# A change to a kernel

A Trainium2 kernel in raw Bass. Each change is traced through the code before it is run; then its result is given, and at the end why.

## The inputs

From the reference program:

~~~python
kernel_name = 'mk_xattn_ffn_d1_seqx_r4_2a7713'
~~~

The reference program's inputs, by name, type and shape:

~~~text
x: float32 [2, 1024, 256]
ctx_1024: float32 [2, 64, 256]
L0_xattn_W1: float32 [256, 256]
L0_xattn_b1: float32 [256]
L0_xattn_W2: float32 [256, 256]
L0_xattn_b2: float32 [256]
L0_xattn_gamma: float32 [256]
L0_xattn_beta: float32 [256]
L0_ffn_Wr: float32 [8, 256]
L0_ffn_W1: float32 [8, 1024, 256]
L0_ffn_W2: float32 [8, 256, 512]
~~~

## The kernel

This version passes the check below. Parts that the changes do not touch are left out, as marked.

~~~python
import concourse.bass as bass
# ... lines 2 to 8 stand in the diff
    P = 128
    N, D = x.shape
    B, U, _ = ctx_kv.shape
    E, _, F2 = eW1.shape
    F = F2 // 2
    KD = D // P
    KF = F // P
    T = N // P
    G = 4
    NG = T // G
    TH = T // B
    TOPK = 2
    Q32 = TOPK * T
    NS = TOPK * T + E - 1
# ... lines 23 to 26 left out
    xT_v = xT.rearrange("(k p) n -> p k n", p=P)
    out_v = out[0:N, :].rearrange("(t p) c -> p t c", p=P)
    flat_v = flat_dram.rearrange("(t p) c -> p t c", p=P)
    w1_v = eW1.rearrange("e (k p) f -> p e k f", p=P)
    w2_v = eW2.rearrange("e (k p) c -> p e k c", p=P)
    ctx = ExitStack()
    with ctx:
        def sb(name, shape, dt=f32):
# ... lines 35 to 54 stand in the diff
        aw2 = sb("aw2", [P, KD, D])
# ... lines 56 to 64 stand in the diff
        betaB = sb("betaB", [P, D])
        ident = sb("ident", [P, P])
        zero = sb("zero", [P, D])
# ... lines 68 to 85 left out
        prio = sb("prio", [P, E])
        tri = sb("tri", [P, P], bf16)
        onesb = sb("onesb", [P, P], bf16)
        first0 = sb("first0", [P, E, T])
        ones8 = sb("ones8", [P, E])
        iota_s = sb("iota_s", [P, NS])
        iota_p = sb("iota_p", [P, P])
        pairv = sb("pairv", [P, Q32])
        pcol = sb("pcol", [P, 2])
        eid = sb("eid", [1, NS], i32)
        slotw = sb("slotw", [P, NS])
# ... lines 97 to 146 stand in the diff
        psO = [bank[4], bank[5]]
        psT = [bank[6], bank[7]]
        psG, psV, psY = [bank[0], bank[1]], [bank[2], bank[3]], [bank[4], bank[5]]
        psX, psA = bank[6], bank[7]
        psC, psR = bank[2], bank[3]
# ... lines 152 to 159 stand in the diff
        k_stats, k_mean, k_cent, kT_tr, kT_ok = sem("k_stats"), sem("k_mean"), sem("k_cent"), sem("kT_tr"), sem("kT_ok")
        w1g_ok, b1_mm, b1_ok, bb_d, bb_ok = sem("w1g_ok"), sem("b1_mm"), sem("b1_ok"), sem("bb_d"), sem("bb_ok")
        stats_d = [sem(f"stats_d{n}") for n in range(4)]
        mv_ok = [sem(f"mv_ok{n}") for n in range(4)]
        ve_ok = [sem(f"ve_ok{n}") for n in range(4)]
        rstd_ok = [sem(f"rstd_ok{n}") for n in range(4)]
        mr_ok = [sem(f"mr_ok{n}") for n in range(4)]
        nmr_ok = [sem(f"nmr_ok{n}") for n in range(4)]
        r16_ok, q_ok = sem("r16_ok"), sem("q_ok")
        score_mm, mx_ok, nb_ok, exp_ok = sem("score_mm"), sem("mx_ok"), sem("nb_ok"), sem("exp_ok")
        pT_tr, pT_ok, pv_mm, rz_ok, z_ok = sem("pT_tr"), sem("pT_ok"), sem("pv_mm"), sem("rz_ok"), sem("z_ok")
        n_ok, nT_tr, nT_ok, h_mm, h_ok, f_mm = sem("n_ok"), sem("nT_tr"), sem("nT_ok"), sem("h_mm"), sem("h_ok"), sem("f_mm")
        ng_ok, u_ok, xb_ok, v_ok, x1_ok = sem("ng_ok"), sem("u_ok"), sem("xb_ok"), sem("v_ok"), sem("x1_ok")
        flat_ok, fT_tr, fT_ok, lg_mm, lg_ok = sem("flat_ok"), sem("fT_tr"), sem("fT_ok"), sem("lg_mm"), sem("lg_ok")
# ... lines 174 to 223 stand in the diff
            nc.gpsimd.memset(ident[:], 0.0).then_inc(ident0, 1)
            nc.gpsimd.memset(wr[:], 0.0).then_inc(wr0, 1)
            pool.wait_ge(ident0, 1)
            nc.gpsimd.affine_select(out=ident[:], in_=ident[:], compare_op=ALU.not_equal, fill=1.0, base=0,
                                    pattern=[[-1, P]], channel_multiplier=1).then_inc(ident_ok, 1)
            nc.gpsimd.memset(mhalf[:], -0.5).then_inc(cst_tmp, 1)
            nc.gpsimd.memset(cscale[:], SCALE).then_inc(cst_tmp, 1)
# ... lines 231 to 236 left out
            def norm(n, g):
                ts = slice(G * g, G * g + G)
                pool.wait_ge(mv_ok[n], G * g + G)
                nc.gpsimd.tensor_tensor(ve[:, n, ts, :], mv[:, n, :, :], epsr[:, 1 if n in (1, 2) else 0, :, :],
                                        ALU.add).then_inc(ve_ok[n], 1)
                pool.wait_ge(ve_ok[n], g + 1)
                nc.gpsimd.tensor_tensor(rstd[:, n, ts], ve[:, n, ts, 1], mhalf[:], ALU.pow).then_inc(rstd_ok[n], 1)
                if n == 2:
                    return
                pool.wait_ge(rstd_ok[n], g + 1)
                nc.gpsimd.tensor_tensor(mr[:, n, ts], ve[:, n, ts, 0], rstd[:, n, ts], ALU.mult).then_inc(mr_ok[n], 1)
                if n == 0:
                    nc.gpsimd.tensor_tensor(r16[:, ts], rstd[:, n, ts], cscale[:], ALU.mult).then_inc(r16_ok, 1)
                pool.wait_ge(mr_ok[n], g + 1)
                nc.gpsimd.tensor_tensor(nmr[:, n, ts], mr[:, n, ts], cneg[:], ALU.mult).then_inc(nmr_ok[n], 1)
            def gamma_n(g):
                for j in range(G):
                    r = G * (g % 2) + j
                    pool.wait_ge(n_ok, G * g + j + 1)
                    nc.gpsimd.tensor_tensor(zn[:, r, :], nf[:, r, :], gammaB[:], ALU.mult).then_inc(ng_ok, 1)
            def x_beta(g):
# ... lines 258 to 297 stand in the diff
                                    ALU.mult).then_inc(slotsw_ok, 1)
# ... lines 299 to 305 stand in the diff
                nc.gpsimd.indirect_dma_start(X[:, s % NX, :], None, flat_dram[:, :],
                                             bass.IndirectOffsetOnAxis(gi[:, s:s + 1], 0)).then_inc(gathered[s % NX], 16)
            for s in range(NX - 1):
                gather(s)
            for s in range(NS):
                if s + NX - 1 < NS:
# ... lines 312 to 319 left out
        def _(act):
# ... lines 321 to 329 left out
            def exponentials(g):
# ... lines 331 to 334 left out
                for j in range(G):
                    t = G * g + j
                    nc.scalar.activation(prob[:, j, :], psS[:, j * B * U + b * U:j * B * U + (b + 1) * U], ACT.Exp,
                                         scale=r16[:, t:t + 1], bias=nb[:, t:t + 1],
                                         accum_out=zsum[:, t:t + 1]).then_inc(exp_ok, 1)
            def take_prob_t(g):
                act.wait_ge(pT_tr, g + 1)
                if g > 0:
# ... lines 343 to 348 stand in the diff
                normalise(1, zn, G * (g % 2), nf, G * (g % 2), g, n_ok)
            def take_n_t(g):
# ... lines 351 to 365 left out
            def expert_rows(g):
                act.wait_ge(nT_tr, g + 1)
                act.wait_ge(ng_ok, G * g + G)
                normalise(3, xs, G * g, nf, G * (g % 2), g, flat_ok)
            def take_f_t(g):
                act.wait_ge(fT_tr, g + 1)
                if g + 1 < NG:
                    act.wait_ge(h_mm, KD * (g + 2))
                else:
# ... lines 375 to 380 stand in the diff
            exponentials(0)
            for i in range(NG + 2):
                if 1 <= i <= NG:
# ... lines 384 to 391 stand in the diff
                    expert_rows(i - 2)
                    take_f_t(i - 2)
                if i < NG:
# ... lines 395 to 413 stand in the diff
                    act.wait_ge(scattered, 16 * (s - 1))
                nc.scalar.activation(Y[:, b, :], psY[b][:, 0:D], ACT.Copy, scale=slotw[:, bass.ds(s, 1)]).then_inc(Y_ok, 1)
            take_xt(0, 0, True)
# ... lines 417 to 438 stand in the diff
            dve.wait_ge(kv_in, 16)
            for b in range(B):
                nc.vector.bn_stats(kst[:, b, :], kv[:, b, :]).then_inc(k_stats, 1)
            dve.wait_ge(k_stats, B)
            for b in range(B):
# ... lines 444 to 457 left out
            def maxima(g):
                ts, b = slice(G * g, G * g + G), g // (NG // B)
                dve.wait_ge(score_mm, g + 1)
                sc = psS[:, :].rearrange("p (t u) -> p t u", t=G)[:, :, b * U:(b + 1) * U]
                nc.vector.reduce_max(mx[:, ts], sc, AX.X).then_inc(mx_ok, 1)
                dve.wait_ge(mx_ok, g + 1)
                dve.wait_ge(r16_ok, g + 1)
                nc.vector.scalar_tensor_tensor(out=nb[:, ts], in0=mx[:, ts], scalar=-1.0, in1=r16[:, ts],
                                               op0=ALU.mult, op1=ALU.mult).then_inc(nb_ok, 1)
# ... lines 467 to 493 left out
            def after_attention(g):
# ... lines 495 to 500 left out
                for t in range(G * g, G * g + G):
                    nc.vector.scalar_tensor_tensor(out=xs[:, t, :], in0=qu[:, t, :], scalar=rstd[:, 2, t:t + 1],
                                                   in1=xs[:, t, :], op0=ALU.mult, op1=ALU.add).then_inc(x1_ok, 1)
                dve.wait_ge(x1_ok, G * g + G)
                norm_stats(3, g, xs, G * g)
            def take_logits(g):
# ... lines 507 to 521 stand in the diff
                nc.vector.tensor_copy(bbp[:, a, :], bb[:, a, :]).then_inc(bb_ok if a == 2 else bb_d, 1)
# ... lines 523 to 528 stand in the diff
                if i >= 3:
                    take_logits(i - 3)
                if i < NG:
                    attended(i)
                if 1 <= i <= NG:
# ... lines 534 to 541 stand in the diff
                ins.then_inc(step, 1)
                dve.wait_ge(step, n[0])
            v = nc.vector
# ... lines 545 to 553 stand in the diff
                link(v.reduce_max(m12[:, c, :], src[:], AX.X))
                link(v.tensor_tensor(pick[:], src[:], bc(m12[:, c, :, None], TE), ALU.is_ge))
                link(v.tensor_tensor(pick[:], pick[:], prioB, ALU.mult))
                link(v.reduce_max(pmax[:, c, :], pick[:], AX.X))
                link(v.tensor_tensor(oh[:, c, :, :], bc(pmax[:, c, :, None], TE), prioB, ALU.is_equal))
# ... lines 559 to 582 left out
            link(v.reduce_sum(pos[:].rearrange("p (c t) -> p c t", c=TOPK), rsel[:], AX.X))
            link(v.tensor_copy(posi[:], pos[:]))
            v.tensor_scalar(hii[:], posi[:], P.bit_length() - 1, None, ALU.logical_shift_right).then_inc(step, 1)
            n[0] += 1
            link(v.tensor_scalar(loi[:], posi[:], P - 1, None, ALU.bitwise_and))
            v.tensor_copy(hif[:], hii[:]).then_inc(step, 1)
# ... lines 589 to 603 stand in the diff
            v.tensor_scalar(padg[:], sval, 0.5, pcol[:, 0:1], ALU.is_lt, ALU.mult).then_inc(step, 1)
            n[0] += 3
            link(v.tensor_scalar(pads[:], sval, 0.5, pcol[:, 1:2], ALU.is_lt, ALU.mult))
            link(v.tensor_tensor(stok[:], sk[:], sval, ALU.add))
            v.scalar_tensor_tensor(out=gi[:], in0=padg[:], scalar=-1.0, in1=stok[:], op0=ALU.add, op1=ALU.add).then_inc(step, 1)
            n[0] += 1
            link(v.scalar_tensor_tensor(out=si[:], in0=pads[:], scalar=-1.0, in1=stok[:], op0=ALU.add, op1=ALU.add))
            v.engine_nop().then_inc(route_ok, 1)
            def product(s, b, early=False):
                dve.wait_ge(val_mm, s + 1)
                dve.wait_ge(silu_ok, s + 1)
# ... lines 615 to 636 stand in the diff
            pe.wait_ge(k_cent, B)
            for k in range(KD):
                for b in range(B):
                    c = (k * B + b) * U
                    last = nc.tensor.transpose(psT[0][:, c:c + U], kc[:, b, k * P:(k + 1) * P], ident[0:U, 0:U])
            last.then_inc(kT_tr, 1)
            def scores(g):
                pe.wait_ge(xT_in[g], 16)
                if g == 0:
                    pe.wait_ge(kT_ok, 1)
# ... lines 647 to 655 stand in the diff
                pe.wait_ge(exp_ok, G * g + G)
                if g > 0:
                    pe.wait_ge(pT_ok, g)
                for j in range(G):
                    last = nc.tensor.transpose(psPT[0:U, j * P:(j + 1) * P], prob[:, j, :], ident[:])
                last.then_inc(pT_tr, 1)
            def pv(g):
                pe.wait_ge(pT_ok, g + 1)
                for j in range(G):
# ... lines 665 to 669 left out
                    last = nc.tensor.matmul(psO[j // 2][:, (j % 2) * D:(j % 2 + 1) * D], probT[:, j * P:(j + 1) * P],
# ... lines 671 to 673 left out
            def rows_t(g, tr):
                for k in range(KD):
                    for j in range(G):
                        last = nc.tensor.transpose(psT[k][:, j * P:(j + 1) * P], nf[:, G * (g % 2) + j, k * P:(k + 1) * P],
# ... lines 678 to 686 left out
            def ffn_up(g):
# ... lines 688 to 691 left out
                for m in range(KD):
# ... lines 693 to 696 left out
                    for k in range(KD):
                        last = nc.tensor.matmul(psH[m][:], aw1g[:, k, m * P:(m + 1) * P], nT[:, k, :],
                                                start=(k == 0), stop=(k == KD - 1))
                    last.then_inc(h_mm, 1)
# ... lines 701 to 706 stand in the diff
                    if j % 2 == 0:
# ... lines 708 to 714 left out
                    last = nc.tensor.matmul(o, ones3[:], bb3[:], start=False, stop=True)
# ... lines 716 to 763 left out
            nc.tensor.matmul(psC[:, 0:T * E], tri[:], both[:], start=True, stop=True)
            nc.tensor.matmul(psC[:, T * E:2 * T * E], onesb[:], both[:], start=True, stop=True).then_inc(count_mm, 1)
            pe.wait_ge(slots_ok, 1)
# ... lines 767 to 816 stand in the diff
                gate(s, b, e)
                act_t(s - 1, 1 - b)
                val(s, b, e)
                if n is not None:
# ... lines 821 to 847 left out
def kernel(x, ctx_1024, L0_xattn_W1, L0_xattn_b1, L0_xattn_W2, L0_xattn_b2, L0_xattn_gamma, L0_xattn_beta,
# ... lines 849 to 854 left out
    Bb, R, D = x.shape
    N = Bb * R
# ... lines 857 to 874 left out
    flat_dram = nc.dram_tensor("flat_rows", (N, D), mybir.dt.float32, kind="Internal").ap()
# ... lines 876 to 879 left out
~~~

## The check

Each version is built for the chip and then run in the instruction-level simulator with its race detector on. The run must end, and the outputs must be finite and agree with the reference within bounds. A version can fail by a data race, a semaphore race, a deadlock, NaN or inf, wrong values, a read of memory that it has not written, or a refusal by the build. The simulator fills memory that was never written with NaN and refuses most reads of bytes that still belong to an earlier tile.

## Change 1, to the kernel above

~~~diff
--- before.py
+++ after.py
@@ -2,7 +2,7 @@
 from concourse import mybir
 from contextlib import ExitStack
 def xattn_then_sparse_experts(nc, x, xT, ctx_kv, aW1, aW2, vec_cols, b2, gamma, beta, WrT, eW1, eW2, flat_dram, out):
-    f32, bf16, i32 = mybir.dt.float32, mybir.dt.bfloat16, mybir.dt.int32
+    f32, f32r, bf16, i32 = mybir.dt.float32, mybir.dt.float32r, mybir.dt.bfloat16, mybir.dt.int32
     ACT = mybir.ActivationFunctionType
     ALU = mybir.AluOpType
     AX = mybir.AxisListType
@@ -35,20 +35,27 @@
             return ctx.enter_context(nc.sbuf_tensor(name, shape, dt))
         def sem(name):
             return ctx.enter_context(nc.semaphore(name))
-        W1 = sb("expert_w1", [P, E, KD, F2])
-        W2 = sb("expert_w2", [P, E, KF, D])
-        xs = sb("xs", [P, T, D])
-        qu = sb("qu", [P, T, D])
+        W1h = sb("expert_w1_high", [P, E, KD, F2], f32r)
+        W2h = sb("expert_w2_high", [P, E, KF, D], f32r)
+        late = sb("late", [P, (E * KD * F2 + E * KF * D) // 2])
+        W1l = late[:, 0:E * KD * F2 // 2].bitcast(bf16).rearrange("p (e k f) -> p e k f", e=E, k=KD)
+        W2l = late[:, E * KD * F2 // 2:].bitcast(bf16).rearrange("p (e k c) -> p e k c", e=E, k=KF)
+        xs = late[:, 2 * T * D:3 * T * D].rearrange("p (t c) -> p t c", t=T)
+        qu = late[:, T * D:2 * T * D].rearrange("p (t c) -> p t c", t=T)
         zn = sb("zn", [P, 2 * G, D])
-        nf = sb("nf", [P, 2 * G, D])
-        xt_area = sb("xt_area", [P, KD * N])
-        xTs = xt_area[:, :].rearrange("p (k n) -> p k n", k=KD)
-        nT = sb("nT", [P, KD, G * P])
-        hT = sb("hT", [P, KD, G * P])
+        work = sb("work", [P, 2 * KD * G * P + 2 * G * D])
+        nT = work[:, 0:KD * G * P].rearrange("p (k n) -> p k n", k=KD)
+        hT = work[:, KD * G * P:2 * KD * G * P].rearrange("p (k n) -> p k n", k=KD)
+        nf = work[:, 2 * KD * G * P:].rearrange("p (t c) -> p t c", c=D)
+        xt_area = sb("xt_area", [P, 2 * KD * G * P])
+        xTs = xt_area[:, :].rearrange("p (g k n) -> p g k n", g=2, k=KD)
         prob = sb("prob", [P, G, U])
         probT = sb("probT", [U, G * P])
         kv = sb("kv", [U, B, D])
-        kc = sb("kc", [U, B, D])
+        kc = work[0:U, 0:B * D].rearrange("p (b c) -> p b c", b=B)
+        rows = work[0:1, 2 * D:4 * D].rearrange("p (a c) -> p a c", a=2)
+        bb = work[0:1, 4 * D:7 * D].rearrange("p (a c) -> p a c", a=3)
+        bbp = work[0:1, 7 * D:9 * D - D // 2].bitcast(bf16).rearrange("p (a c) -> p a c", a=3)
         kT = sb("kT", [P, KD, B * U])
         aw1 = sb("aw1", [P, KD, D])
         aw1g = sb("aw1g", [P, KD, D])
@@ -56,9 +63,6 @@
         wr = sb("wr", [P, KD, P])
         cols = sb("cols", [P, 3, KD])
         b1f = sb("b1f", [P, KD])
-        rows = sb("rows", [1, 2, D])
-        bb = sb("bb", [1, 3, D])
-        bbp = sb("bbp", [1, 3, D], bf16)
         bb3 = sb("bb3", [3, D], bf16)
         ones3 = sb("ones3", [3, P], bf16)
         gammaB = sb("gammaB", [P, D])
@@ -97,50 +101,84 @@
         gi = sb("gi", [P, NS], i32)
         si = sb("si", [P, NS], i32)
         both = sb("both", [P, T * E], bf16)
-        free = {"zn": 0, "nf": 0}
+        free = [0]
         zn_flat = zn[:, :, :].rearrange("p t c -> p (t c)")
-        nf_flat = nf[:, :, :].rearrange("p t c -> p (t c)")
-        def scratch(where, *dims):
+        def scratch(*dims):
             size = 1
             for d in dims:
                 size *= d
-            src = zn_flat if where == "zn" else nf_flat
-            ap = src[:, free[where]:free[where] + size]
-            free[where] += size
+            ap = zn_flat[:, free[0]:free[0] + size]
+            free[0] += size
             names = "abc"[:len(dims)]
             if len(dims) == 1:
                 return ap
             return ap.rearrange(f"p ({' '.join(names)}) -> p {' '.join(names)}", **dict(zip(names, dims)))
         lg = sb("lg", [P, T, E])
-        lg2, pick = scratch("zn", T, E), scratch("zn", T, E)
-        oh = scratch("zn", TOPK, T * E).rearrange("p c (t e) -> p c t e", t=T)
-        rsel = scratch("nf", TOPK, T * E).rearrange("p c (t e) -> p c t e", t=T)
-        totE, incl, excl = scratch("zn", E, T), scratch("zn", E, T), scratch("zn", E, T)
-        base, rank = scratch("zn", T, E), scratch("zn", T, E)
-        m12, pmax = scratch("zn", TOPK, T), scratch("zn", TOPK, T)
-        dm, ex, den = scratch("zn", T), scratch("zn", T), scratch("zn", T)
-        pos, hif, lof = scratch("zn", Q32), scratch("zn", Q32), scratch("zn", Q32)
-        posi, hii, loi = (scratch("zn", Q32).bitcast(i32) for _ in range(3))
-        ntf, ends, starts = scratch("nf", E), scratch("nf", E), scratch("nf", E)
-        tp, nti = scratch("nf", E).bitcast(i32), scratch("nf", E).bitcast(i32)
-        ge = scratch("nf", NS, E)[0:1]
-        eidf = scratch("nf", NS)[0:1]
-        sk, stok, padg, pads = (scratch("nf", NS) for _ in range(4))
-        assert free["zn"] <= 2 * G * D and free["nf"] <= 2 * G * D
-        ohlo = xt_area[:, :].rearrange("p (q n) -> p q n", q=Q32)
-        slots = qu[:, :, :].rearrange("p t c -> p (t c)")[:, 0:Q32 * 3 * NS].rearrange(
+        lg2, pick = scratch(T, E), scratch(T, E)
+        oh = scratch(TOPK, T * E).rearrange("p c (t e) -> p c t e", t=T)
+        rsel = scratch(TOPK, T * E).rearrange("p c (t e) -> p c t e", t=T)
+        totE, incl, excl = scratch(E, T), scratch(E, T), scratch(E, T)
+        base, rank = scratch(T, E), scratch(T, E)
+        m12, pmax = scratch(TOPK, T), scratch(TOPK, T)
+        dm, ex, den = scratch(T), scratch(T), scratch(T)
+        pos, hif, lof = scratch(Q32), scratch(Q32), scratch(Q32)
+        posi, hii, loi = (scratch(Q32).bitcast(i32) for _ in range(3))
+        ntf, ends, starts = scratch(E), scratch(E), scratch(E)
+        tp, nti = scratch(E).bitcast(i32), scratch(E).bitcast(i32)
+        ge = probT[0:1, 0:NS * E].rearrange("p (s e) -> p s e", e=E)
+        eidf = probT[0:1, NS * E:NS * E + NS]
+        sk, stok, padg, pads = (scratch(NS) for _ in range(4))
+        assert free[0] <= 2 * G * D and NS * (E + 1) <= G * P
+        NO = 16
+        ohlo = xt_area[:, :].rearrange("p (q n) -> p q n", q=NO)
+        slots = work[:, 0:Q32 * 3 * NS].rearrange(
             "p (q a s) -> p q a s", q=Q32, a=3)
-        at = [0]
-        def area(n):
-            at[0] += n
-            return xt_area[:, at[0] - n:at[0]]
+        at = [0, 0]
+        def area(i, n):
+            at[i] += n
+            return (work, xt_area)[i][:, at[i] - n:at[i]]
         NX = 4
         X = zn_flat[:, 0:NX * D].rearrange("p (b c) -> p b c", b=NX)
-        XT = area(2 * D).rearrange("p (b k n) -> p b k n", b=2, k=KD)
-        S = area(2 * F).rearrange("p (b f) -> p b f", b=2)
-        A = area(2 * F).rearrange("p (b f) -> p b f", b=2)
-        AT = area(F).rearrange("p (k n) -> p k n", k=KF)
-        Y = area(2 * D).rearrange("p (b c) -> p b c", b=2)
+        XTb = area(0, D).bitcast(bf16).rearrange("p (b k n) -> p b k n", b=2, k=KD)
+        S = area(0, 2 * F).rearrange("p (b f) -> p b f", b=2)
+        A = area(0, 2 * F).rearrange("p (b f) -> p b f", b=2)
+        Y = area(1, 2 * D).rearrange("p (b c) -> p b c", b=2)
+        ATb = area(1, F // 2).bitcast(bf16).rearrange("p (k n) -> p k n", k=KF)
+        chunks, frees = [], []
+        def w1_chunks(e, free_at):
+            for k in range(KD):
+                chunks.append((w1_v[:, e, k, :], W1h[:, e, k, :], W1l[:, e, k, :]))
+                frees.append(free_at)
+        def w2_chunk(e, free_at):
+            chunks.append((w2_v[:, e, :, :], W2h[:, e, :, :].rearrange("p k c -> p (k c)"),
+                           W2l[:, e, :, :].rearrange("p k c -> p (k c)")))
+            frees.append(free_at)
+        for e in range(E // 2):
+            w1_chunks(e, None)
+        for g in range(NG):
+            w1_chunks(E // 2 + g, ("qu", g))
+            if g > 0:
+                w2_chunk(2 * g - 2, ("xs", g - 1))
+                w2_chunk(2 * g - 1, ("xs", g - 1))
+        w2_chunk(E - 2, ("xs", NG - 1))
+        w2_chunk(E - 1, ("xs", NG - 1))
+        NC = len(chunks)
+        EARLY = 2 * (NG + 1)
+        DVE_CHUNKS = (11, 13, 15, 17, 19)
+        spare = xt_area[:, :].rearrange("p (b f) -> p b f", b=2)
+        place = [c % 2 if c < EARLY else (2, 3, 0, 1)[(c - EARLY) % 4] for c in range(NC)]
+        def staged(c):
+            return stage[:, place[c], :] if place[c] < 2 else spare[:, place[c] - 2, :]
+        def uses(c):
+            return place[:c + 1].count(place[c])
+        def before(c):
+            return max((d for d in range(c) if place[d] == place[c]), default=None)
+        def split_count(c):
+            return sum((d in DVE_CHUNKS) == (c in DVE_CHUNKS) for d in range(c + 1))
+        with nc.sbuf_tensor("stage", [P, 2, F2], f32) as stage:
+            pass
+        XTh, XTl = (sb(name, [P, 2, KD, P], f32r) for name in ("XT_high", "XT_low"))
+        ATh, ATl = (sb(name, [P, KF, P], f32r) for name in ("AT_high", "AT_low"))
         bank = [ctx.enter_context(nc.psum_tensor(f"bank{i}", [P, 512], f32)) for i in range(8)]
         psH = [bank[0], bank[1]]
         psS, psPT = bank[2], bank[3]
@@ -152,8 +190,11 @@
         kv_in, aw_in, vec_in, wr_in = sem("kv_in"), sem("aw_in"), sem("vec_in"), sem("wr_in")
         x_in = [sem(f"x_in{g}") for g in range(NG)]
         xT_in = [sem(f"xT_in{g}") for g in range(NG)]
-        bc_in, ew_in = sem("bc_in"), sem("ew_in")
-        rows_out, bb3_in = sem("rows_out"), sem("bb3_in")
+        bc_in = sem("bc_in")
+        stage_in = [sem(f"stage_in{b}") for b in range(4)]
+        high_ok, low_pool, low_dve = sem("high_ok"), sem("low_pool"), sem("low_dve")
+        bb3_in, spare_out = sem("bb3_in"), sem("spare_out")
+        x1_out = [sem(f"x1_out{g}") for g in range(NG)]
         flat_out = [sem(f"flat_out{g}") for g in range(NG)]
         ident0, ident_ok, zero_ok, ones3_ok, wr0 = sem("ident0"), sem("ident_ok"), sem("zero_ok"), sem("ones3_ok"), sem("wr0")
         cst_tmp, const_ok = sem("cst_tmp"), sem("const_ok")
@@ -174,50 +215,99 @@
         step = sem("step")
         ohhi_ok, slotsw_ok = sem("ohhi_ok"), sem("slotsw_ok")
         dm_ok, ex_ok, both_ok, count_mm = sem("dm_ok"), sem("ex_ok"), sem("both_ok"), sem("count_mm")
-        ohlo_ok, slots_ok, slot_mm, route_ok = sem("ohlo_ok"), sem("slots_ok"), sem("slot_mm"), sem("route_ok")
+        ohlo_ok, slots_ok, ohlo_mm, route_ok = sem("ohlo_ok"), sem("slots_ok"), sem("ohlo_mm"), sem("route_ok")
         gathered = [sem(f"gathered{b}") for b in range(NX)]
         scattered = sem("scattered")
-        X_tr, XT_ok, gate_mm, val_mm = sem("X_tr"), sem("XT_ok"), sem("gate_mm"), sem("val_mm")
-        silu_ok, A_ok, A_tr, AT_ok, y_mm, Y_ok = sem("silu_ok"), sem("A_ok"), sem("A_tr"), sem("AT_ok"), sem("y_mm"), sem("Y_ok")
+        X_tr, XTh_ok, XTb_ok, XTl_ok = sem("X_tr"), sem("XTh_ok"), sem("XTb_ok"), sem("XTl_ok")
+        gate_mm, val_mm = sem("gate_mm"), sem("val_mm")
+        silu_ok, A_ok, A_tr, y_mm, Y_ok = sem("silu_ok"), sem("A_ok"), sem("A_tr"), sem("y_mm"), sem("Y_ok")
+        ATh_ok, ATb_ok, ATl_ok = sem("ATh_ok"), sem("ATb_ok"), sem("ATl_ok")
         block = ctx.enter_context(nc.Block())
         def bc(ap, shape):
             return ap.broadcast_to(shape)
+        def wait_split(eng, c):
+            eng.wait_ge(low_dve if c in DVE_CHUNKS else low_pool, split_count(c))
+        def wait_place(eng, c):
+            if frees[c] is not None:
+                what, g = frees[c]
+                eng.wait_ge(x1_ok, G * g + G)
+                if what == "xs":
+                    eng.wait_ge(x1_out[g], 16)
+                    eng.wait_ge(flat_ok, G * g + G)
+        def split_low(eng, c):
+            eng.wait_ge(high_ok, c + 1)
+            wait_place(eng, c)
+            low = chunks[c][2]
+            eng.tensor_tensor(low, staged(c), chunks[c][1].bitcast(f32), ALU.subtract).then_inc(
+                low_dve if c in DVE_CHUNKS else low_pool, 1)
         @block.sync
         def _(sp):
             sp.dma_start(kv[:], ctx_kv.rearrange("b u c -> u b c")).then_inc(kv_in, 16)
-            def load_rows(g):
-                ts, cs = slice(g * G, (g + 1) * G), slice(g * G * P, (g + 1) * G * P)
+            def load_x(g):
+                ts = slice(g * G, (g + 1) * G)
                 sp.dma_start(xs[:, ts, :], x_v[:, ts, :]).then_inc(x_in[g], 16)
-                sp.dma_start(xTs[:, :, cs], xT_v[:, :, cs]).then_inc(xT_in[g], 16)
-            load_rows(0)
-            load_rows(1)
+            def load_xT(g):
+                if g >= 2:
+                    sp.wait_ge(score_mm, g - 1)
+                sp.dma_start(xTs[:, g % 2, :, :], xT_v[:, :, g * G * P:(g + 1) * G * P]).then_inc(xT_in[g], 16)
+            def load_chunk(c):
+                if before(c) is not None:
+                    wait_split(sp, before(c))
+                elif place[c] >= 2:
+                    sp.wait_ge(score_mm, NG)
+                src = chunks[c][0]
+                dst = staged(c)
+                if len(src.shape) == 3:
+                    dst = dst.rearrange("p (k c) -> p k c", k=KF)
+                sp.dma_start(dst, src).then_inc(stage_in[place[c]], 16)
+            def store_x1(g):
+                ts = slice(G * g, G * g + G)
+                sp.wait_ge(x1_ok, G * g + G)
+                sp.dma_start(out_v[:, ts, :], xs[:, ts, :]).then_inc(x1_out[g], 16)
+            def store_flat(g):
+                ts, rs = slice(G * g, G * g + G), slice(G * (g % 2), G * (g % 2) + G)
+                sp.wait_ge(flat_ok, G * g + G)
+                sp.dma_start(flat_v[:, ts, :], nf[:, rs, :]).then_inc(flat_out[g], 16)
+            load_x(0)
+            load_xT(0)
             sp.dma_start(cols[:], vec_cols).then_inc(vec_in, 16)
             sp.dma_start(rows[0:1, 0, :], b2[None, :]).then_inc(vec_in, 16)
             sp.dma_start(rows[0:1, 1, :], beta[None, :]).then_inc(vec_in, 16)
             sp.dma_start(aw1[:], aW1.rearrange("(k p) n -> p k n", p=P)).then_inc(aw_in, 16)
-            sp.dma_start(aw2[:], aW2.rearrange("(k p) n -> p k n", p=P)).then_inc(aw_in, 16)
+            load_x(1)
+            load_xT(1)
             sp.dma_start(gammaB[:], bc(gamma[None, :], (P, D))).then_inc(bc_in, 16)
             sp.dma_start(betaB[:], bc(beta[None, :], (P, D))).then_inc(bc_in, 16)
-            load_rows(2)
-            load_rows(3)
+            sp.dma_start(aw2[:], aW2.rearrange("(k p) n -> p k n", p=P)).then_inc(aw_in, 16)
+            load_chunk(0)
+            load_chunk(1)
+            load_x(2)
             sp.wait_ge(wr0, 1)
             sp.dma_start(wr[:, :, 0:E], WrT.rearrange("(k p) e -> p k e", p=P)).then_inc(wr_in, 16)
             sp.wait_ge(zero_ok, 1)
-            sp.dma_start(out[N:N + P, :], zero[:]).then_inc(rows_out, 16)
+            sp.dma_start(out[N:N + P, :], zero[:]).then_inc(spare_out, 16)
             sp.wait_ge(bb_ok, 1)
             for a in range(3):
                 sp.dma_start(bb3[a:a + 1, :], bbp[0:1, a, :]).then_inc(bb3_in, 16)
-            for e in range(E):
-                sp.dma_start(W1[:, e, :, :], w1_v[:, e, :, :]).then_inc(ew_in, 16)
-                sp.dma_start(W2[:, e, :, :], w2_v[:, e, :, :]).then_inc(ew_in, 16)
+            load_x(3)
+            for i in range(NG + 1):
+                if i + 2 < NG:
+                    load_xT(i + 2)
+                for c in (2 * i + 2, 2 * i + 3):
+                    if c < EARLY:
+                        load_chunk(c)
+                if i >= 2:
+                    store_flat(i - 2)
+                if i >= 1:
+                    store_x1(i - 1)
+            for c in range(EARLY, EARLY + 4):
+                load_chunk(c)
+            store_flat(NG - 1)
+            for c in range(EARLY + 4, NC):
+                load_chunk(c)
+            sp.wait_ge(spare_out, 16)
             for g in range(NG):
-                ts, rs = slice(G * g, G * g + G), slice(G * (g % 2), G * (g % 2) + G)
-                sp.wait_ge(x1_ok, G * g + G)
-                sp.dma_start(out_v[:, ts, :], xs[:, ts, :]).then_inc(rows_out, 16)
-                sp.wait_ge(flat_ok, G * g + G)
-                sp.dma_start(flat_v[:, ts, :], nf[:, rs, :]).then_inc(flat_out[g], 16)
-            sp.wait_ge(rows_out, 16 * (NG + 1))
-            for g in range(NG):
+                sp.wait_ge(x1_out[g], 16)
                 sp.wait_ge(flat_out[g], 16)
         @block.gpsimd
         def _(pool):
@@ -258,40 +348,47 @@
                 pool.wait_ge(q_ok, G * g + G)
                 for t in range(G * g, G * g + G):
                     nc.gpsimd.tensor_tensor(xs[:, t, :], xs[:, t, :], betaB[:], ALU.add).then_inc(xb_ok, 1)
-            for g in range(NG):
-                norm(0, g)
-                if g == 0:
-                    nc.gpsimd.memset(ones3[:], 1.0).then_inc(ones3_ok, 1)
-                    nc.gpsimd.memset(zero[:], 0.0).then_inc(zero_ok, 1)
+            norm(0, 0)
+            nc.gpsimd.memset(ones3[:], 1.0).then_inc(ones3_ok, 1)
+            nc.gpsimd.memset(zero[:], 0.0).then_inc(zero_ok, 1)
+            norm(0, 1)
+            nc.gpsimd.memset(onesb[:], 1.0).then_inc(cst_tmp, 1)
+            nc.gpsimd.memset(first0[:], 1.0).then_inc(cst_tmp, 1)
+            nc.gpsimd.memset(ones8[:], 1.0).then_inc(cst_tmp, 1)
+            nc.gpsimd.iota(iota_s[:], [[1, NS]], base=0, channel_multiplier=0,
+                           allow_small_or_imprecise_dtypes=True).then_inc(cst_tmp, 1)
+            nc.gpsimd.iota(iota_p[:], [[1, P]], base=0, channel_multiplier=0,
+                           allow_small_or_imprecise_dtypes=True).then_inc(cst_tmp, 1)
+            nc.gpsimd.iota(prio[:], [[-1, E]], base=E, channel_multiplier=0,
+                           allow_small_or_imprecise_dtypes=True).then_inc(cst_tmp, 1)
+            nc.gpsimd.iota(pairv[:], [[P, Q32]], base=1, channel_multiplier=1,
+                           allow_small_or_imprecise_dtypes=True).then_inc(cst_tmp, 1)
+            nc.gpsimd.iota(pcol[:], [[N, 2]], base=1, channel_multiplier=1,
+                           allow_small_or_imprecise_dtypes=True).then_inc(cst_tmp, 1)
+            pool.wait_ge(cst_tmp, 14)
+            nc.gpsimd.affine_select(out=tri[:], in_=onesb[:], compare_op=ALU.is_gt, fill=0.0, base=0,
+                                    pattern=[[1, P]], channel_multiplier=-1).then_inc(const_ok, 1)
+            nc.gpsimd.memset(first0[:, :, 0:1], 0.0).then_inc(const_ok, 1)
             pool.wait_ge(bc_in, 32)
+            x_beta(0)
             for i in range(NG + 1):
                 if i < NG:
-                    x_beta(i)
                     norm(1, i)
                 if i > 0:
                     norm(2, i - 1)
                 if i < NG:
                     gamma_n(i)
-                if i == 0:
-                    nc.gpsimd.memset(onesb[:], 1.0).then_inc(cst_tmp, 1)
-                    nc.gpsimd.memset(first0[:], 1.0).then_inc(cst_tmp, 1)
-                    nc.gpsimd.memset(ones8[:], 1.0).then_inc(cst_tmp, 1)
-                    nc.gpsimd.iota(iota_s[:], [[1, NS]], base=0, channel_multiplier=0,
-                                   allow_small_or_imprecise_dtypes=True).then_inc(cst_tmp, 1)
-                    nc.gpsimd.iota(iota_p[:], [[1, P]], base=0, channel_multiplier=0,
-                                   allow_small_or_imprecise_dtypes=True).then_inc(cst_tmp, 1)
-                    nc.gpsimd.iota(prio[:], [[-1, E]], base=E, channel_multiplier=0,
-                                   allow_small_or_imprecise_dtypes=True).then_inc(cst_tmp, 1)
-                    nc.gpsimd.iota(pairv[:], [[P, Q32]], base=1, channel_multiplier=1,
-                                   allow_small_or_imprecise_dtypes=True).then_inc(cst_tmp, 1)
-                    nc.gpsimd.iota(pcol[:], [[N, 2]], base=1, channel_multiplier=1,
-                                   allow_small_or_imprecise_dtypes=True).then_inc(cst_tmp, 1)
-                    pool.wait_ge(cst_tmp, 14)
-                    nc.gpsimd.affine_select(out=tri[:], in_=onesb[:], compare_op=ALU.is_gt, fill=0.0, base=0,
-                                            pattern=[[1, P]], channel_multiplier=-1).then_inc(const_ok, 1)
-                    nc.gpsimd.memset(first0[:, :, 0:1], 0.0).then_inc(const_ok, 1)
-                else:
+                if i + 2 < NG:
+                    norm(0, i + 2)
+                split_low(nc.gpsimd, 2 * i)
+                if i > 0:
                     norm(3, i - 1)
+                if i + 1 < NG:
+                    x_beta(i + 1)
+                split_low(nc.gpsimd, 2 * i + 1)
+            for c in range(EARLY, NC):
+                if c not in DVE_CHUNKS:
+                    split_low(nc.gpsimd, c)
             pool.wait_ge(ohhi_ok, 1)
             nc.gpsimd.tensor_tensor(slots[:, :, 1, :], slots[:, :, 2, :],
                                     bc(wts[:].rearrange("p c t -> p (c t)")[:, :, None], (P, Q32, NS)),
@@ -299,7 +396,8 @@
             pool.wait_ge(route_ok, 1)
             for g in range(NG):
                 pool.wait_ge(flat_out[g], 16)
-            pool.wait_ge(rows_out, 16 * (NG + 1))
+                pool.wait_ge(x1_out[g], 16)
+            pool.wait_ge(spare_out, 16)
             def gather(s):
                 if s >= NX:
                     pool.wait_ge(X_tr, s - NX + 1)
@@ -343,6 +441,8 @@
                     act.wait_ge(pv_mm, 2 * g)
                 nc.scalar.copy(probT[:], psPT[0:U, :]).then_inc(pT_ok, 1)
             def attention_rows(g):
+                if g == 0:
+                    act.wait_ge(bb3_in, 48)
                 if g >= 2:
                     act.wait_ge(flat_out[g - 2], 16)
                     act.wait_ge(fT_tr, g - 1)
@@ -375,6 +475,9 @@
                     act.wait_ge(lg_mm, NG - 1)
                 for k in range(KD):
                     nc.scalar.copy(nT[:, k, :], psT[k][:]).then_inc(fT_ok, 1)
+            def split_high(c):
+                act.wait_ge(stage_in[place[c]], 16 * uses(c))
+                nc.scalar.copy(chunks[c][1], staged(c)).then_inc(high_ok, 1)
             act.wait_ge(kT_tr, 1)
             nc.scalar.copy(kT[:], psT[0][:, 0:B * KD * U].rearrange("p (k n) -> p k n", k=KD)).then_inc(kT_ok, 1)
             queries(0)
@@ -384,8 +487,12 @@
                     take_n_t(i - 1)
                 if i < NG:
                     take_prob_t(i)
+                if i <= NG:
+                    split_high(2 * i)
                 if 1 <= i <= NG:
                     relu(i - 1)
+                if i <= NG:
+                    split_high(2 * i + 1)
                 if i + 1 < NG:
                     queries(i + 1)
                 if i >= 2:
@@ -395,19 +502,35 @@
                     attention_rows(i)
                 if i + 1 < NG:
                     exponentials(i + 1)
+                if i == NG:
+                    for c in range(EARLY, EARLY + 4):
+                        split_high(c)
+            for c in range(EARLY + 4, NC):
+                split_high(c)
             act.wait_ge(dm_ok, 1)
             nc.scalar.activation(ex[:], dm[:], ACT.Exp).then_inc(ex_ok, 1)
             act.wait_ge(route_ok, 1)
+            act.wait_ge(low_dve, len(DVE_CHUNKS))
+            act.wait_ge(low_pool, NC - len(DVE_CHUNKS))
             def take_xt(s, b, early=False):
                 act.wait_ge(X_tr, s + 1)
                 if not early:
                     act.wait_ge(val_mm, s - 1)
-                nc.scalar.copy(XT[:, b, :, :], psX[:, 0:D].rearrange("p (k n) -> p k n", k=KD)).then_inc(XT_ok, 1)
+                ps = psX[:, 0:D].rearrange("p (k n) -> p k n", k=KD)
+                nc.scalar.copy(XTh[:, b, :, :], ps).then_inc(XTh_ok, 1)
+                nc.scalar.copy(XTb[:, b, :, :], ps).then_inc(XTb_ok, 1)
             def silu(s, b, early=False):
                 act.wait_ge(gate_mm, s + 1)
                 if not early:
                     act.wait_ge(A_ok, s - 1)
                 nc.scalar.activation(S[:, b, :], psG[b][:], ACT.Silu).then_inc(silu_ok, 1)
+            def take_at(s, first=False):
+                act.wait_ge(A_tr, s + 1)
+                if not first:
+                    act.wait_ge(y_mm, s)
+                ps = psA[:].rearrange("p (k n) -> p k n", k=KF)
+                nc.scalar.copy(ATh[:], ps).then_inc(ATh_ok, 1)
+                nc.scalar.copy(ATb[:], ps).then_inc(ATb_ok, 1)
             def weigh(s, b, early=False):
                 act.wait_ge(y_mm, s + 1)
                 if not early:
@@ -417,22 +540,28 @@
             silu(0, 0, True)
             take_xt(1, 1, True)
             silu(1, 1, True)
+            take_at(0, True)
             take_xt(2, 0)
             weigh(0, 0, True)
             silu(2, 0)
+            take_at(1)
             take_xt(3, 1)
             weigh(1, 1, True)
             with act.Fori(0, (NS - 5) // 2) as i:
                 for b in (1, 0):
                     s = 2 * i + 4 - b
                     silu(s, b)
+                    take_at(s - 1)
                     take_xt(s + 1, 1 - b)
                     weigh(s - 1, 1 - b)
             silu(NS - 2, 1)
+            take_at(NS - 3)
             take_xt(NS - 1, 0)
             weigh(NS - 3, 0)
             silu(NS - 1, 0)
+            take_at(NS - 2)
             weigh(NS - 2, 1)
+            take_at(NS - 1)
             weigh(NS - 1, 0)
         @block.vector
         def _(dve):
@@ -507,15 +636,11 @@
                 dve.wait_ge(lg_mm, g + 1)
                 nc.vector.tensor_copy(lg[:, G * g:G * g + G, :],
                                       psH[1][:, :].rearrange("p (t n) -> p t n", t=G)[:, :, 0:E]).then_inc(lg_ok, 1)
-            for g in range(NG):
+            def x_stats(g):
                 dve.wait_ge(x_in[g], 16)
                 norm_stats(0, g, xs, G * g)
-                if g == 0:
-                    maxima(0)
-            dve.wait_ge(aw_in, 32)
+            x_stats(0)
             dve.wait_ge(vec_in, 48)
-            for k in range(KD):
-                nc.vector.tensor_scalar(aw1g[:, k, :], aw1[:, k, :], cols[:, 0, k:k + 1], None, ALU.mult).then_inc(w1g_ok, 1)
             nc.vector.tensor_tensor(bb[:, 0, :], rows[0:1, 0, :], rows[0:1, 1, :], ALU.add).then_inc(bb_d, 1)
             for a in range(3):
                 dve.wait_ge(bb_d, 2 * a + 1)
@@ -523,6 +648,11 @@
                 if a < 2:
                     dve.wait_ge(bb_d, 2 * a + 2)
                     nc.vector.tensor_tensor(bb[:, a + 1, :], bb[:, a, :], bbp[:, a, :], ALU.subtract).then_inc(bb_d, 1)
+            maxima(0)
+            x_stats(1)
+            dve.wait_ge(aw_in, 32)
+            for k in range(KD):
+                nc.vector.tensor_scalar(aw1g[:, k, :], aw1[:, k, :], cols[:, 0, k:k + 1], None, ALU.mult).then_inc(w1g_ok, 1)
             dve.wait_ge(b1_mm, 1)
             nc.vector.tensor_tensor(b1f[:], psH[0][:, 0:KD], cols[:, 2, :], ALU.add).then_inc(b1_ok, 1)
             for i in range(NG + 3):
@@ -534,8 +664,13 @@
                     ffn_sum(i - 1)
                 if i + 1 < NG:
                     maxima(i + 1)
+                if i + 2 < NG:
+                    x_stats(i + 2)
                 if 1 <= i <= NG:
                     after_attention(i - 1)
+                if i == NG:
+                    for c in DVE_CHUNKS:
+                        split_low(nc.vector, c)
             n = [0]
             def link(ins):
                 n[0] += 1
@@ -545,9 +680,7 @@
             TE = (P, T, E)
             dve.wait_ge(const_ok, 2)
             dve.wait_ge(lg_ok, NG)
-            dve.wait_ge(flat_out[NG - 2], 16)
-            dve.wait_ge(flat_out[NG - 1], 16)
-            dve.wait_ge(fT_tr, NG)
+            dve.wait_ge(n_ok, T)
             prioB = bc(prio[:, None, :], TE)
             for c in range(TOPK):
                 src = (lg, lg2)[c]
@@ -589,15 +722,24 @@
             n[0] += 1
             link(v.tensor_copy(lof[:], loi[:]))
             QS = (P, Q32, NS)
+            dve.wait_ge(flat_out[NG - 2], 16)
+            dve.wait_ge(flat_out[NG - 1], 16)
+            dve.wait_ge(fT_tr, NG)
+            dve.wait_ge(lg_mm, NG)
             v.tensor_tensor(slots[:, :, 2, :], bc(iota_s[:, None, :], QS), bc(hif[:, :, None], QS), ALU.is_equal).then_inc(ohhi_ok, 1)
             dve.wait_ge(ohhi_ok, 1)
             v.tensor_tensor(slots[:, :, 0, :], slots[:, :, 2, :], bc(pairv[:, :, None], QS), ALU.mult).then_inc(slots_ok, 1)
+            for c in range(NC):
+                if place[c] >= 2 and c not in DVE_CHUNKS:
+                    wait_split(dve, c)
             for q in range(Q32):
-                v.tensor_scalar(ohlo[:, q, :], iota_p[:], lof[:, q:q + 1], None, ALU.is_equal).then_inc(ohlo_ok, 1)
+                if q >= NO:
+                    dve.wait_ge(ohlo_mm, q - NO + 1)
+                v.tensor_scalar(ohlo[:, q % NO, :], iota_p[:], lof[:, q:q + 1], None, ALU.is_equal).then_inc(ohlo_ok, 1)
             link(v.tensor_tensor(ge[:], bc(iota_s[0:1, :, None], (1, NS, E)), bc(ends[0:1, None, :], (1, NS, E)), ALU.is_ge))
             link(v.reduce_sum(eidf[:], ge[:], AX.X))
             link(v.tensor_scalar(eid[:], eidf[:], float(E - 1), None, ALU.min))
-            dve.wait_ge(slot_mm, 1)
+            dve.wait_ge(ohlo_mm, Q32)
             sval = psR[:, 0:NS]
             v.tensor_copy(slotw[:], psR[:, NS:2 * NS]).then_inc(step, 1)
             v.tensor_scalar(sk[:], sval, N + 0.5, -float(N), ALU.is_gt, ALU.mult).then_inc(step, 1)
@@ -615,22 +757,41 @@
                 if not early:
                     dve.wait_ge(A_tr, s - 1)
                 v.tensor_tensor(A[:, b, :], psV[b][:], S[:, b, :], ALU.mult).then_inc(A_ok, 1)
-            def take_at(s, first=False):
-                dve.wait_ge(A_tr, s + 1)
+            def low_xt(s, b, early=False):
+                dve.wait_ge(XTh_ok, s + 1)
+                dve.wait_ge(XTb_ok, s + 1)
+                if not early:
+                    dve.wait_ge(val_mm, s - 1)
+                v.tensor_tensor(XTl[:, b, :, :], psX[:, 0:D].rearrange("p (k n) -> p k n", k=KD),
+                                XTh[:, b, :, :].bitcast(f32), ALU.subtract).then_inc(XTl_ok, 1)
+            def low_at(s, first=False):
+                dve.wait_ge(ATh_ok, s + 1)
+                dve.wait_ge(ATb_ok, s + 1)
                 if not first:
                     dve.wait_ge(y_mm, s)
-                v.tensor_copy(AT[:], psA[:].rearrange("p (k n) -> p k n", k=KF)).then_inc(AT_ok, 1)
+                v.tensor_tensor(ATl[:], psA[:].rearrange("p (k n) -> p k n", k=KF), ATh[:].bitcast(f32),
+                                ALU.subtract).then_inc(ATl_ok, 1)
+            low_xt(0, 0, True)
+            low_xt(1, 1, True)
             product(0, 0, True)
-            take_at(0, True)
+            low_at(0, True)
+            low_xt(2, 0)
             product(1, 1, True)
-            take_at(1)
+            low_at(1)
+            low_xt(3, 1)
             product(2, 0)
-            with dve.Fori(0, (NS - 3) // 2) as i:
+            with dve.Fori(0, (NS - 5) // 2) as i:
                 for b in (1, 0):
                     s = 2 * i + 4 - b
-                    take_at(s - 1)
+                    low_at(s - 1)
+                    low_xt(s + 1, 1 - b)
                     product(s, b)
-            take_at(NS - 1)
+            low_at(NS - 3)
+            low_xt(NS - 1, 0)
+            product(NS - 2, 1)
+            low_at(NS - 2)
+            product(NS - 1, 0)
+            low_at(NS - 1)
         @block.tensor
         def _(pe):
             pe.wait_ge(ident_ok, 1)
@@ -647,9 +808,8 @@
                 else:
                     pe.wait_ge(exp_ok, G * g)
                 for j in range(G):
-                    t = G * g + j
                     for k in range(KD):
-                        last = nc.tensor.matmul(psS[:, j * B * U:(j + 1) * B * U], xTs[:, k, t * P:(t + 1) * P], kT[:, k, :],
+                        last = nc.tensor.matmul(psS[:, j * B * U:(j + 1) * B * U], xTs[:, g % 2, k, j * P:(j + 1) * P], kT[:, k, :],
                                                 start=(k == 0), stop=(k == KD - 1))
                 last.then_inc(score_mm, 1)
             def prob_t(g):
@@ -701,6 +861,7 @@
             def ffn_down(g):
                 pe.wait_ge(h_ok, KD * (g + 1))
                 if g == 0:
+                    pe.wait_ge(aw_in, 32)
                     pe.wait_ge(bb3_in, 48)
                     pe.wait_ge(ones3_ok, 1)
                 for j in range(G):
@@ -767,50 +928,66 @@
             pe.wait_ge(slotsw_ok, 1)
             for q in range(Q32):
                 pe.wait_ge(ohlo_ok, q + 1)
-                last = nc.tensor.matmul(psR[:, 0:3 * NS], ohlo[:, q, :], slots[:, q, :, :].rearrange("p a s -> p (a s)"),
-                                        start=(q == 0), stop=(q == Q32 - 1))
-            last.then_inc(slot_mm, 1)
+                nc.tensor.matmul(psR[:, 0:3 * NS], ohlo[:, q % NO, :], slots[:, q, :, :].rearrange("p a s -> p (a s)"),
+                                 start=(q == 0), stop=(q == Q32 - 1)).then_inc(ohlo_mm, 1)
             pe.wait_ge(route_ok, 1)
-            pe.wait_ge(ew_in, 32 * E)
+            pe.wait_ge(high_ok, NC)
+            pe.wait_ge(low_dve, len(DVE_CHUNKS))
+            pe.wait_ge(low_pool, NC - len(DVE_CHUNKS))
             def expert(s):
                 return pe.value_load(eid[0:1, bass.ds(s, 1)], min_val=0, max_val=E - 1)
-            def w1_at(e, k, h):
-                return W1[:, bass.ds(e, 1), k, h * F:(h + 1) * F].rearrange("p a f -> p (a f)")
+            def w1_at(w, e, k, h):
+                return w[:, bass.ds(e, 1), k, h * F:(h + 1) * F].rearrange("p a f -> p (a f)")
+            def w2_at(w, e, k):
+                return w[:, bass.ds(e, 1), k, :].rearrange("p a c -> p (a c)")
             def rows_in(s, x, n, first=False):
                 pe.wait_ge(gathered[x], 16 * n)
                 if not first:
-                    pe.wait_ge(XT_ok, s)
+                    pe.wait_ge(XTl_ok, s)
                 for k in range(KD):
                     last = nc.tensor.transpose(psX[:, k * P:(k + 1) * P], X[:, x, k * P:(k + 1) * P], ident[:])
                 last.then_inc(X_tr, 1)
             def gate(s, b, e, early=False):
-                pe.wait_ge(XT_ok, s + 1)
+                pe.wait_ge(XTh_ok, s + 1)
                 if not early:
                     pe.wait_ge(silu_ok, s - 1)
                 for k in range(KD):
-                    last = nc.tensor.matmul(psG[b][:], XT[:, b, k, :], w1_at(e, k, 1), start=(k == 0), stop=(k == KD - 1))
+                    nc.tensor.matmul(psG[b][:], XTh[:, b, k, :], w1_at(W1h, e, k, 1), start=(k == 0), stop=False)
+                pe.wait_ge(XTb_ok, s + 1)
+                for k in range(KD):
+                    nc.tensor.matmul(psG[b][:], XTb[:, b, k, :], w1_at(W1l, e, k, 1), start=False, stop=False)
+                pe.wait_ge(XTl_ok, s + 1)
+                for k in range(KD):
+                    last = nc.tensor.matmul(psG[b][:], XTl[:, b, k, :], w1_at(W1h, e, k, 1), start=False, stop=(k == KD - 1))
                 last.then_inc(gate_mm, 1)
             def val(s, b, e, early=False):
                 if not early:
                     pe.wait_ge(A_ok, s - 1)
-                for k in range(KD):
-                    last = nc.tensor.matmul(psV[b][:], XT[:, b, k, :], w1_at(e, k, 0), start=(k == 0), stop=(k == KD - 1))
+                parts = ((XTh, W1h), (XTb, W1l), (XTl, W1h))
+                for i, (xp, wp) in enumerate(parts):
+                    for k in range(KD):
+                        last = nc.tensor.matmul(psV[b][:], xp[:, b, k, :], w1_at(wp, e, k, 0),
+                                                start=(i == 0 and k == 0), stop=(i == 2 and k == KD - 1))
                 last.then_inc(val_mm, 1)
             def act_t(s, b, first=False):
                 pe.wait_ge(A_ok, s + 1)
                 if not first:
-                    pe.wait_ge(AT_ok, s)
+                    pe.wait_ge(ATl_ok, s)
                 for k in range(KF):
                     last = nc.tensor.transpose(psA[:, k * P:(k + 1) * P], A[:, b, k * P:(k + 1) * P], ident[:])
                 last.then_inc(A_tr, 1)
             def down(s, b, e, early=False):
-                pe.wait_ge(AT_ok, s + 1)
+                pe.wait_ge(ATh_ok, s + 1)
                 if not early:
                     pe.wait_ge(Y_ok, s - 1)
                 for k in range(KF):
-                    last = nc.tensor.matmul(psY[b][:, 0:D], AT[:, k, :],
-                                            W2[:, bass.ds(e, 1), k, :].rearrange("p a c -> p (a c)"),
-                                            start=(k == 0), stop=(k == KF - 1))
+                    nc.tensor.matmul(psY[b][:, 0:D], ATh[:, k, :], w2_at(W2h, e, k), start=(k == 0), stop=False)
+                pe.wait_ge(ATb_ok, s + 1)
+                for k in range(KF):
+                    nc.tensor.matmul(psY[b][:, 0:D], ATb[:, k, :], w2_at(W2l, e, k), start=False, stop=False)
+                pe.wait_ge(ATl_ok, s + 1)
+                for k in range(KF):
+                    last = nc.tensor.matmul(psY[b][:, 0:D], ATl[:, k, :], w2_at(W2h, e, k), start=False, stop=(k == KF - 1))
                 last.then_inc(y_mm, 1)
             def steady(s, b, x, n):
                 e = expert(s)
~~~

### Trace

1. Hunks in order.
- `f32r` is added.
- `W1h/W2h` are f32r. `late` holds `W1l`, `W2l`, `xs` and `qu`. `work` holds `nT`, `hT`, `nf`, `kc`, `rows`, `bb` and `bbp`. `xt_area` shrinks to two group slots.
- Routing scratch moves wholly into `zn`, with `ge/eidf` in `probT`. `slots` moves to `work`, and `ohlo` gets 16 slots.
- A chunk list is added with `place`, `before` and `split_count`. `stage` is aliased by `XTh/XTl/ATh/ATl`.
- Semaphores: `stage_in`, `high_ok`, `low_pool`, `low_dve`, `x1_out`, `spare_out`, `ohlo_mm`, and the XT/AT ones.
- The SP block is rewritten around `load_x`, `load_xT`, `load_chunk`, `store_x1` and `store_flat`.
- The Pool loop is reordered and gains `split_low`.
- ACT gains `split_high`, a `bb3_in` wait and `take_at`.
- DVE gains `x_stats`, five splits, `low_xt` and `low_at`.
- PE indexes `xTs[:, g % 2, ...]`, and gate, val and down become three-part products.

2. Sizes. Four groups are loaded by `load_rows(0..3)` in the old code, so NG=4, G=4, T=16, N=2048. With `psT[0]`, `psT[1]` used as `psT[k]`, KD=2 and D=256. `psA` of 512 columns gives KF=4, F=512, F2=1024. `DVE_CHUNKS` reaching 19 fits E=8, NS=39. `late` is 12288 floats: `W1l` 0..8191, `W2l` 8192..12287, `qu` 4096..8191, `xs` 8192..12287. Expert 4+g of `W1l` takes exactly group g of `qu`, and experts 2g, 2g+1 of `W2l` take group g of `xs`. This matches `frees`.

3. Scratch. The `zn` total is 1908 floats against 2048, and 39*9=351 against 512 for `probT`. `slots` needs 32*3*39=3744 of the 4096 floats in `work`. The assert holds. `stage` has 2048 floats, and the four aliases have 512 each. ACT waits `low_dve` 5 and `low_pool` 19 before writing `XTh`, and DVE writes `XTl` only after `XTh_ok`, so those bytes are ordered.

4. Does `bbp` collide with `nf`? `bbp` spans 1792..2175 of `work`, and `nf` starts at 2048. ACT's first write of `nf` is in `attention_rows(0)`, after `act.wait_ge(bb3_in, 48)`. That count needs all three copies out of `bbp`, which closes it. `kc` lies under `nT`, and ACT waits `kT_tr` before anything else.

5. Chunk table. Chunks 0..9 have place c%2, and 10..23 cycle 2,3,0,1. `before(2)=0`, `before(4)=2`, `before(6)=4`. Every chunk below 10 is split by Pool, so `split_count(4)=5`. `wait_split(sp, 4)` is therefore `low_pool >= 5`, which only Pool's `split_low` of chunk 4 can complete.

6. SP loop, i=0. `load_xT(2)` waits `score_mm` 1. Chunk 2 waits `low_pool` 1 and chunk 3 waits `low_pool` 2. Pool at i=0 runs `norm(1,0)`, `gamma_n(0)`, `norm(0,2)`, `split_low(0)`, `x_beta(1)`, `split_low(1)`. `gamma_n(0)` needs `n_ok` 1..4 from `attention_rows(0)`, which needs no flat store. `norm(0,2)` needs DVE's `x_stats(2)`, and `x_beta(1)` needs `queries(1)`. On the printed waits these can all proceed, and `low_pool` reaches 2.

7. i=1. SP: `load_xT(3)` waits `score_mm` 2, and chunks 4 and 5 wait `low_pool` 3 and 4; then `store_x1(0)`. Pool: `norm(1,1)`, `norm(2,0)`, `gamma_n(1)`, `norm(0,3)`, `split_low(2)`, `norm(3,0)`, `x_beta(2)`, `split_low(3)`. ACT: `split_high(2)`, `relu(0)`, `split_high(3)`, `queries(2)`, `attention_rows(1)`. Since g=1 is below 2, there is no `flat_out` wait. `low_pool` reaches 4 and SP moves to i=2.

8. i=2, the first trip with a flat store. SP's order is `load_chunk(6)`, `load_chunk(7)`, then `if i >= 2: store_flat(i - 2)`. `load_chunk(6)` runs `wait_split(sp, before(c))`, that is `low_pool >= 5`. Can Pool supply it while SP stands there? Pool at i=2 has `norm(1,2)`, `norm(2,1)`, `gamma_n(2)`, `norm(0,4)` skipped, then `split_low(nc.gpsimd, 4)`. `gamma_n(2)` begins with `pool.wait_ge(n_ok, G * g + j + 1)`, that is `n_ok >= 9`.

9. Who raises `n_ok` to 9? Only `normalise(1, zn, ..., n_ok)` in `attention_rows(2)`. Its body for g=2 starts with `act.wait_ge(flat_out[g - 2], 16)`, that is `flat_out[0]`. ACT reaches it at i=2 after `expert_rows(0)` and `take_f_t(0)`. `flat_out[0]` is incremented by one instruction, the DMA in `store_flat(0)`, which SP issues only after chunks 6 and 7.

10. The ring is therefore: SP at chunk 6 waits for Pool's chunk 4; Pool waits in `gamma_n(2)` for `n_ok` 9; ACT waits in `attention_rows(2)` for `flat_out[0]`; SP has `store_flat(0)` behind chunk 6. Could another path break it? `split_low(4)` has no second caller, since `DVE_CHUNKS` starts at 11. `store_flat(0)` is called only from the loop at i=2. ACT's group 0 rows, which raise `flat_ok` to 4, do not help, because SP has not reached that wait. Each block is one instruction stream, so a wait holds what follows it. The old code had no such ring: SP's stores stood behind waits on `x1_ok` and `flat_ok` alone.

11. Might an off-by-one in the counts save it? Pool has passed `split_low` of 0,1 at i=0 and 2,3 at i=1, exactly 4 increments. Chunk 6 needs 5. It does not.

12. Later places, briefly. DVE's five splits at i=4 wait on `high_ok` up to 20, whose producers follow `take_f_t(3)` on ACT. That needs `lg_mm` 3; the PE order is in left-out lines. `ohlo` waits for the Pool splits of chunks 10, 14, 18, 22 and 23, and its reuse is held by `ohlo_mm`. `psX` and `psA` are read by DVE only after both ACT copies, and PE rewrites them only after `XTl_ok` or `ATl_ok`, so no two engines share the bank. Matmul pairs are f32r with f32r and bf16 with bf16. XT and AT overwrites are held by `val_mm` and `y_mm`.

13. Weighing. No race or missing writer was found before the third trip. The ring of step 10 depends on no timing and is met before any expert work. A refusal by the build, for instance over the freed `stage` name, is possible, but no printed line establishes it. The forecast is that the run stops with SP, Pool and ACT waiting on each other.

Verdict before the run: it deadlocks (chance of passing: 4 in 100).

### Result

The version deadlocked.

~~~text
DeadlockException: Deadlock detected!
simulate(): machine quiescent with 18 timeline(s) still parked — deadlock:
  core 0 I-1360: parked on SemWait { wait: SyncWait { sync_type: semaphore, id: 176, ant_name: Some("exp_ok"), wait_mode: sem_ge_imm, wait_value: Some(16), wait_reg: None }, receive_overhead_ns: 7 }
  core 0 I-1917: parked on SemWait { wait: SyncWait { sync_type: semaphore, id: 182, ant_name: Some("n_ok"), wait_mode: sem_ge_imm, wait_value: Some(12), wait_reg: None }, receive_overhead_ns: 12 }
  core 0 I-295: parked on SemWait { wait: SyncWait { sync_type: semaphore, id: 182, ant_name: Some("n_ok"), wait_mode: sem_ge_imm, wait_value: Some(9), wait_reg: None }, receive_overhead_ns: 35 }
[cut]
~~~

## Trying a fix

Step 10 names the ring. The message's `n_ok` 9 is Pool in `gamma_n(2)`; `exp_ok` 16 is DVE in `attended(3)`, whose exponentials ACT issues after `attention_rows(2)`. `store_flat(i - 2)` must be issued before the chunks whose place Pool frees only after that group's rows.

~~~diff
--- before.py
+++ after.py
@@ -294,9 +294,9 @@
                 if i + 2 < NG:
                     load_xT(i + 2)
+                if i >= 2:
+                    store_flat(i - 2)
                 for c in (2 * i + 2, 2 * i + 3):
                     if c < EARLY:
                         load_chunk(c)
-                if i >= 2:
-                    store_flat(i - 2)
                 if i >= 1:
                     store_x1(i - 1)
~~~

At i=2, `store_flat(0)` needs `flat_ok` 4, which ACT raises after splitting chunks 4 and 5, both already loaded. `flat_out[0]` then frees ACT, Pool and chunk 6; i=3 repeats this with chunks 6 and 7. No count or buffer changes. The remaining risk is a later fault that the ring hid, in the late splits, in the left-out PE order or in the new expert products. Chance of passing: 86 in 100.

The patched version passed the check.

The pass confirms that no wait in the patched order goes unmet and that no later fault was hidden; no chip ran it. The patch cures the fault. It gives up nothing that the failing order could do: chunk 6 waits for Pool's split of chunk 4, which needs `flat_out[0]`, and chunk 8 waits for the split of chunk 6, which needs `flat_out[1]`. "only after that group's rows" is loose: `store_flat(0)` stores group 0, while chunk 6 waits behind `attention_rows(2)`. Placing `exp_ok` 16 at DVE rests on left-out lines; PE's `prob_t(3)` has the same wait, but PE stands before it, in `attention_t(2)`, at `n_ok` 12.

## Why change 1 failed

The rule comes from the code: a store that frees a buffer must not sit in the queue behind a wait whose producer needs that buffer freed. Before the change, SP's queue held no refill that waited on Pool. A chip would be harmed too (not run): these are semaphore waits nothing can meet, and the Trainium skill's page on debugging hangs lists an unsatisfiable set of waits as a cause.

The trace in hindsight. The trace's forecast was right. Steps 8 to 10 decided it, and step 11's count of four increments against five holds.

Step 10 says the old stores stood behind "`x1_ok` and `flat_ok` alone"; the old SP queue also waited earlier on `wr0`, `zero_ok` and `bb_ok`.

Step 12 says the producers of `high_ok` up to 20 "follow `take_f_t(3)`"; those for chunks 10 to 13, which meet the DVE waits of 12 and 14, follow `take_f_t(2)`. Only 14 onward follow `take_f_t(3)`.

Step 12's doubt about `lg_mm` 3 rested on left-out PE lines. The patched version keeps the DVE splits, so the check met no deadlock there. The doubt in step 13 about a build refusal over `stage` is settled too: the version reached the simulator.

To carry over. When buffer-refill loads that wait for their buffer's consumer are put into a DMA queue that also issues stores, follow each refill's wait through the other engines and check that none of them needs a store queued behind that refill, running trips until every buffer in the chain has been reused, since the stores' buffer may be reused later than the refills' buffer.
